# GCN layer with batch and layer norm, then two gated relational layers

A Trainium2 kernel in raw Bass, and a series of changes to it. Each change is traced through the code, then its result is given.

The block runs a graph convolution with batch norm, Gelu, a residual and layer norm, followed by two gated relational convolutions over N = 625 nodes, handled as five chunks of 125. The tensor engine takes many operands split into high and low parts: the scalar engine rounds most high parts, and the vector engine (the pool engine for `root1`) subtracts the high part to get the low part. Relational weights are built from `basis` parts loaded through a four-slot ring, accumulated in two `psW` banks, merged by `w_first` and `w_merge`, and split by `w_high` and `w_low`. The other products rotate through the four `psM` banks, handed over by `main_full`, `free_act` and `free_dve`, while `psE` holds the edge windows and later the transposed chunks. Counting semaphores such as `root_hi`, `w_both`, `w_hi`, `t_hi`, `t_ready` and `basis_used` order the engines.

## The inputs

The reference program's inputs, by name, type and shape:

~~~text
x: float32 [625, 512]
src: int32 [20625]
dst: int32 [20625]
edge_type_2: int32 [20625]
L0_gnn_W: float32 [512, 512]
L0_gnn_b: float32 [512]
L0_gnn_gamma: float32 [512]
L0_gnn_beta: float32 [512]
L1_gnn_basis1: float32 [30, 512, 512]
L1_gnn_att1: float32 [2, 30]
L1_gnn_gate_w1: float32 [2, 512, 1]
L1_gnn_root1: float32 [512, 512]
L1_gnn_bias1: float32 [512]
L1_gnn_basis2: float32 [30, 512, 512]
L1_gnn_att2: float32 [2, 30]
L1_gnn_gate_w2: float32 [2, 512, 1]
L1_gnn_root2: float32 [512, 512]
L1_gnn_bias2: float32 [512]
~~~

## The kernel

This version passes the check below. Parts that the changes do not touch are left out, as marked.

~~~python
import itertools
from contextlib import ExitStack
import numpy as np
import concourse.bass as bass
from concourse import mybir
F32 = mybir.dt.float32
F32R = mybir.dt.float32r
F16 = mybir.dt.float16
BF16 = mybir.dt.bfloat16
U16 = mybir.dt.uint16
I32 = mybir.dt.int32
ALU = mybir.AluOpType
ACT = mybir.ActivationFunctionType
AX = mybir.AxisListType
P = 128
N = 625
D = 512
E = 20625
NB = 30
R = 2
PC = 125
NC = N // PC
KC = D // P
N2 = N + 1
HALF = ((0, 320), (320, N2 - 320))
T = -(-E // P)
G = 6
NG = T // G
SG = 3
NW = T // SG
W = 16
WIN = R * W
BW = N - 1 + W
ROWS = T // 2
V_GATE, V_BIAS1, V_B, V_GAMMA, V_BETA, NV = 0, 2 * R, 2 * R + 1, 2 * R + 2, 2 * R + 3, 2 * R + 4
assert T == NG * G and T == 2 * ROWS and G == 2 * SG
KB = 16
MB = D // KB
CH = 8
SUB = 4
JB = MB // CH
BG = P // KB
RING = 4
OH = 3 * G
KEYS = NC * WIN
PLACES = PC + PC % 2
WBLK = 6
EPS = 1e-5
WIDE = PC // 16 * 16
SWAPPED = [i ^ 1 for i in range(32)]
FAR = 1024.0
ROUNDING = 1.5 * 2.0 ** 23
def gnn_block(nc, x, src, dst, etype, W0, b0, gamma, beta,
              basis1, att1, gate1, root1, bias1, basis2, att2, gate2, root2, bias2, out):
    ctx = ExitStack()
    def sem(name):
        return ctx.enter_context(nc.semaphore(name))
    def sb(name, shape, dt, scope=ctx):
        return scope.enter_context(nc.sbuf_tensor(name, shape, dt))
    def share(*phases):
        def length(tensors):
            return sum(int(np.prod(shape[1:])) * (2 if dt in (F16, BF16, U16) else 4) for _, shape, dt in tensors)
# ... lines 63 to 74 left out
    with ctx:
# ... lines 76 to 131 left out
        S = sb("S", [P, 2, 2, SUB, KB, R], F32)
# ... lines 133 to 146 left out
        psM = ctx.enter_context(nc.psum_tensor("psM", [P, 4, 512], F32))
        psE = ctx.enter_context(nc.psum_tensor("psE", [P, 2, 512], F32))
        psW = ctx.enter_context(nc.psum_tensor("psW", [P, 2, 512], F32))
# ... lines 150 to 199 left out
        AHEAD_OF_ATT = 2
        def use(name, by):
            uses[name] = len(releaser)
            releaser.append(by)
# ... lines 204 to 218 left out
        NBB = -(-NC * R * NC // 4)
        BB_STEPS = [[]] + [[b for b in (2 * i, 2 * i + 1) if b < NBB] for i in range(2 * KC - 1)]
# ... lines 221 to 231 left out
        ROWS_AT = {(0, 0): 0, (1, 0): 1}
        GATE_AT = {(0, 0): 0, (1, 0): 1}
        GATED = (range(0, HALF[0][1] // PC), range(HALF[0][1] // PC, NC))
# ... lines 235 to 248 left out
        def bank(name):
            return psM[:, uses[name] % 4, :]
        def wait_full(eng, name):
            eng.wait_ge(main_full, uses[name] + 1)
        def release(ins, name, by):
            assert releaser[uses[name]] == by
            ins.then_inc(free_act if by == "act" else free_dve, 1)
        def wait_free(pe, name):
            before = uses[name] - 4
            if before >= 0:
                by = releaser[before]
                pe.wait_ge(free_act if by == "act" else free_dve, releaser[:before + 1].count(by))
        def natural(ap):
            return ap.rearrange("p (k m) -> p m k", k=2 * KB)
        def in_q(ap):
            return ap.rearrange("p (m k) -> p m k", k=2 * KB)
        def q_as_natural(ap):
            return ap.rearrange("p (m k) -> p k m", k=2 * KB)
        def as_natural(ap):
            return ap.rearrange("p (k m) -> p k m", k=2 * KB)
        def bases(q):
            first = min(BG * q, NB - BG)
            return slice(first, first + BG)
        def own(q):
            return BG * q - bases(q).start
        SUMMED = (1, 2, 3)
        AT_ORDER = (1, 0, 2, 3, 4)
        def at_sums(c):
            at = SUMMED.index(c) * BW
            return oh_key[0:PC].rearrange("p t k -> p (t k)").bitcast(U16)[:, at:at + N2]
        def wait_at(eng, c):
            if c in SUMMED:
                eng.wait_ge(at_from_sum, SUMMED.index(c) + 1)
            else:
                eng.wait_ge(at_ready, [a for a in range(NC) if a not in SUMMED].index(c) + 1)
        FIRST_IN = 23
        GELU_FIRST = 2 * PC
        HALF_K = KC // 2
        def turned_from(i):
            what, c = turned[i]
            n = slice(c * PC, (c + 1) * PC)
            if what == "xT":
                return xT[:, :, n], bank(turned[i])[:, 0:KC * PC].rearrange("p (k n) -> p k n", k=KC)
            return w0T[:, c, :], bank(turned[i])
        def w_block(L, kc):
            b = L * KC + kc
            return w03[:, b % WBLK] if b % WBLK < 4 else w45[:, b % WBLK - 4]
        def w_full(pp, r):
            b = pp % WBLK
            return (w03_full[:, b] if b < 4 else w45_full[:, b - 4])[:, r, 1, :]
        def w_free(eng, pp):
            if pp == WBLK - 2:
                eng.wait_ge(adj_used, T)
            elif pp == WBLK - 1:
                eng.wait_ge(root_ready, KC)
            elif pp >= WBLK:
                eng.wait_ge(main_full, uses[("Z", 0, NC - 1, R - 1)] + 1)
        TURN_AT = {0: (AHEAD_OF_ATT,), 1: (AHEAD_OF_ATT + 1, NC - 1), 2: (NC, NC + 1), 3: (NC + 2, NC + 3)}
        XW_AT = (0, 0, 0, 0, 0, 1, 1, 2, 2, 3, 5, 5, 6, 8, 9, 9, 11, 11, 12, 13, 13, 14, 14, 15, 17, 18, 18)
        PARTS_AT = (0, 0, 0, 0, 2, 2, 4, 4, 6, 6, 6, 8, 8, 10, 12, 12, 12, 14, 14, 14, 16, 16, 18, 18, 18, 18, 20)
        MERGE_AT = 13
        MORE_AT = 20
        def edge_rows(eng, a, v, arrived):
            whole = E // (2 * P)
            eng.dma_start(rows_i[0:whole, a], v[0:whole * 2 * P].rearrange("(t h e) -> t h e", h=2, e=P)) \
                .then_inc(arrived, 16)
            eng.dma_start(rows_i[whole:ROWS, a].rearrange("t h e -> t (h e)")[:, 0:E - whole * 2 * P],
                          v[whole * 2 * P:E].rearrange("(t e) -> t e", t=1)).then_inc(arrived, 16)
        block = ctx.enter_context(nc.Block())
        @block.sync
        def _(sp):
            sp.wait_ge(rows_set, 3)
            edge_rows(sp, 1, dst, dst_in)
            for p in (slice(0, WIDE), slice(WIDE, PC)):
                sp.dma_start(xs[p], x.rearrange("(c p) o -> p c o", p=PC)[p]).then_inc(x_in, 16)
            for j in range(JB):
                sp.dma_start(w0_raw[32 * j:32 * j + 32], W0.rearrange("(k c j) o -> j k c o", k=2 * KB, c=KC)[j]) \
                    .then_inc(w0_in, 16)
            def load(n):
                L, c, q = n // (CH * SUB), n // SUB % CH, n % SUB
                if n >= RING:
                    sp.wait_ge(basis_used, n - RING + 1)
                rows = (basis1, basis2)[L][bases(q)].rearrange("b (k h c j) o -> c h (b k) (j o)", k=KB, h=2, c=KC)
                sp.dma_start(ring[:, n % RING].rearrange("p j o -> p (j o)"), rows[c // 2, c % 2]) \
                    .then_inc(basis_in[n % RING], 16)
# ... lines 334 to 339 left out
            for c in range(NC):
                sp.wait_ge(o_ready, c + 1)
                p = slice(0, WIDE)
                sp.dma_start(out.rearrange("(c p) o -> p c o", p=PC)[p, c], xs[p, c]).then_inc(out_done, 16)
            sp.wait_ge(out_done, 16 * 2 * NC)
        @block.gpsimd
        def _(pool):
            chained = [0]
            def link(ins):
                chained[0] += 1
                ins.then_inc(pchain, 1)
                pool.wait_ge(pchain, chained[0])
            at = E % P
            for a, value in enumerate((-1, N - 1, 0)):
                nc.gpsimd.memset(rows_i[64:ROWS, a, 1, at:], value).then_inc(rows_set, 1)
            pool.wait_ge(rows_set, 3)
            link(nc.gpsimd.memset(ident[:], 0.0))
# ... lines 357 to 386 left out
            def inverse_root(t, width, by=rstd_ready):
                nc.gpsimd.tensor_tensor(t, t, mhalf[0:t.shape[0], 0:width], ALU.pow).then_inc(by, 1)
# ... lines 389 to 407 left out
            def root1_low(k):
                pool.wait_ge(root_hi, k + 1)
                nc.gpsimd.tensor_tensor(in_q(root1_lo[:, k]), natural(root1_raw[:, k]), in_q(root1_hi[:, k].bitcast(F32)),
                                        ALU.subtract).then_inc(root_ready, 1)
# ... lines 412 to 436 left out
        def _(pe):
            last = [None]
            def mm3(o, l_hi, l_lo, r_hi, r_lo, start, stop):
                nc.tensor.matmul(o, l_hi, r_hi, start=start, stop=False)
                nc.tensor.matmul(o, l_hi, r_lo, start=False, stop=False)
                last[0] = nc.tensor.matmul(o, l_lo, r_hi, start=False, stop=stop)
            def done():
                last[0].then_inc(main_full, 1)
            def basis_part(n):
                cc, q = n // SUB, n % SUB
# ... lines 447 to 459 left out
            parts_done = [0]
            def basis_upto(n):
                for i in range(parts_done[0], n + 1):
                    basis_part(i)
                parts_done[0] = max(parts_done[0], n + 1)
            pe.wait_ge(consts, 4)
            def edges_turned(name, a):
                wait_free(pe, name)
                for h in range(2):
                    last[0] = nc.tensor.transpose(bank(name)[:, h:T:2], rows_f[:, a, h, :],
                                                  ident[0:ROWS, 0:ROWS])
                done()
# ... lines 472 to 482 left out
            def turn(i):
                what, c = turned[i]
                pe.wait_ge(x_in if what == "xT" else w0_in, 32 if what == "xT" else 16 * JB)
                wait_free(pe, (what, c))
                for k in range(KC):
# ... lines 488 to 494 left out
            def xw_part(i):
                c, k = i // KC, i % KC
                n = slice(c * PC, (c + 1) * PC)
                pe.wait_ge(in_turned, NC + 1 + k if c == 0 else NC + KC)
                if k == 0:
                    wait_free(pe, ("xw", c))
                last[0] = nc.tensor.matmul(bank(("xw", c))[0:PC, :], xT[:, k, n], w0T[:, k], start=(k == 0), stop=(k == KC - 1))
                if k == KC - 1:
                    done()
# ... lines 504 to 518 left out
            def xw_upto(n):
                for i in range(steps_done[0], n):
                    xw_part(i)
                steps_done[0] = max(steps_done[0], n)
# ... lines 523 to 561 left out
            def aggregate0(f, halves):
                for h in halves:
                    wait_free(pe, ("agg0", f, h))
                for s in range(NC):
                    pe.wait_ge(z_ready, s + 1)
                    for h in halves:
                        a, n = HALF[h]
                        for i in range(2):
                            last[0] = nc.tensor.matmul(bank(("agg0", f, h))[:, 0:n], z[:, i, s, f * P:(f + 1) * P],
                                                       AT[:, s, a:a + n], start=(s == 0 and i == 0),
                                                       stop=(s == NC - 1 and i == 1))
# ... lines 573 to 575 left out
            def counts_turned(step):
                for b in BB_STEPS[step]:
                    wait_free(pe, ("bb", b))
                    o = bank(("bb", b)).bitcast(BF16)
                    for i, q in enumerate(range(4 * b, min(4 * b + 4, NC * R * NC))):
                        d, t, s = q // (R * NC), q // NC % R, q % NC
                        last[0] = nc.tensor.transpose(o[0:PC, i * P:i * P + PC],
                                                      B[:, s, t, d * PC:(d + 1) * PC].bitcast(BF16),
                                                      ident16[0:PC, 0:PC])
# ... lines 585 to 587 left out
            for i, (c0, c1) in enumerate(((0, 4), (4, NC))):
                wait_free(pe, ("dinv", i))
                for c in range(c0, c1):
                    last[0] = nc.tensor.matmul(bank(("dinv", i))[:, (c - c0) * PC:(c - c0 + 1) * PC],
                                               ones_f[0:PC, :], diag[:, c, :], start=True, stop=True)
                done()
            basis_upto(FIRST_IN)
            for step in range(2):
                counts_turned(step)
            for f in range(1, KC):
                for h in range(2):
                    aggregate0(f, (h,))
                    counts_turned(2 * f + h)
                basis_upto((None, FIRST_IN + 2, FIRST_IN + 3, FIRST_IN + 5)[f])
            def way_back(f, c):
                pe.wait_ge(gelu_done, f + 1 + (f == KC - 1 and (c + 1) * PC > GELU_FIRST))
                if f == 0:
                    wait_free(pe, ("g", c))
                last[0] = nc.tensor.transpose(bank(("g", c))[0:PC, f * P:(f + 1) * P],
                                              hf[:, f, c * PC:(c + 1) * PC], ident[:])
                if f == KC - 1:
                    done()
            for f in range(KC):
                for c in range(NC - 1):
                    way_back(f, c)
            basis_upto(31)
            for f in range(KC):
                way_back(f, NC - 1)
            def x1_turns(c):
                pe.wait_ge(x1_ready, c + 1)
                if c >= 2:
                    pe.wait_ge(t_ready, c - 1)
                for k in range(KC):
                    b, at = (c % 2, k) if c else (k // HALF_K, k % HALF_K)
                    last[0] = nc.tensor.transpose(psE[:, b, at * PC:(at + 1) * PC], xs[:, c, k * P:(k + 1) * P],
                                                  ident[0:PC, 0:PC])
                last[0].then_inc(x1_turned, 1)
            def gate_rows_of(h):
                a, n = HALF[h]
                pe.wait_ge(gw_ready, 1)
                pe.wait_ge(t_ready, NC + (h + 1) * KC)
                wait_free(pe, ("gate_rows", h))
                for k in range(KC):
                    for i in range(2):
                        last[0] = nc.tensor.matmul(bank(("gate_rows", h))[0:2 * R, 0:n],
                                                   gw_hl[:, 1, k].rearrange("p i r -> p (i r)"),
                                                   h_hl[:, i, k, a:a + n], start=(k + i == 0),
                                                   stop=(k == KC - 1 and i == 1))
                done()
            def gates_turned(h):
                pe.wait_ge(gate_rows_ready, h + 1)
                wait_free(pe, ("gate", h))
                for i, d in enumerate(GATED[h]):
                    last[0] = nc.tensor.matmul(bank(("gate", h))[0:PC, R * i:R * i + R],
                                               gate_rows[:, d * PC:(d + 1) * PC], pair_sum[:], start=True, stop=True)
                done()
            def z_product(L, c, r, ks):
                hl = (hlT, h_hl)[L]
                n = slice(c * PC, (c + 1) * PC)
                if ks.start == 0:
                    wait_free(pe, ("Z", L, c, r))
                for k in ks:
                    pe.wait_ge(w_lo, R * (KC * L + k) + r + 1)
                    w = w_block(L, k)
                    mm3(bank(("Z", L, c, r))[0:PC, :], hl[:, 0, k, n], hl[:, 1, k, n], w[:, r, 0], w[:, r, 1],
                        k == 0, k == KC - 1)
                if ks.stop == KC:
                    done()
            x1_turns(0)
            basis_upto(32)
            pe.wait_ge(first_lo, 1)
            z_product(0, 0, 0, range(0, HALF_K))
            pe.wait_ge(t_ready, 1)
            z_product(0, 0, 0, range(HALF_K, KC - 1))
            z_product(0, 0, 1, range(0, KC - 1))
            x1_turns(1)
            for r in range(R):
                z_product(0, 0, r, range(KC - 1, KC))
            basis_upto(35)
            for c in range(1, NC):
                pe.wait_ge(t_ready, c + 1)
                for r in range(R):
                    z_product(0, c, r, range(KC))
                    if r == 0 and c + 1 < NC:
                        x1_turns(c + 1)
                    basis_upto(35 + 2 * (R * (c - 1) + r + 1))
            pe.wait_ge(root_ready, KC)
            for h, (a, n) in enumerate(HALF):
                for f in range(KC):
                    wait_free(pe, ("h", f, h))
                    for k in range(KC):
                        mm3(bank(("h", f, h))[:, 0:n], root1_hi[:, k, f * P:(f + 1) * P], root1_lo[:, k, f * P:(f + 1) * P],
                            hlT[:, 0, k, a:a + n], hlT[:, 1, k, a:a + n], k == 0, False)
                    for d in range(NC):
                        if f == 0 and h == 0:
                            pe.wait_ge(zg_ready, R * (d + 1))
                        for r in range(R):
                            at = (d * R + r) * N + a
                            for i in range(2):
                                last[0] = nc.tensor.matmul(bank(("h", f, h))[:, 0:n], zg[:, i, d, r, f * P:(f + 1) * P],
                                                           BB[:, at:at + n], start=False,
                                                           stop=(d == NC - 1 and r + i == 2))
                    done()
                    basis_upto((53, 55, 57, 59, 61, 63, 63, 63)[KC * h + f])
            for c in range(NC):
                for r in range(R):
                    if (c, r) in ROWS_AT:
                        gate_rows_of(ROWS_AT[c, r])
                    z_product(1, c, r, range(KC))
                    if (c, r) in GATE_AT:
                        gates_turned(GATE_AT[c, r])
            for c in range(NC):
                wait_free(pe, ("out", c))
# ... lines 701 to 706 left out
                for d in range(NC):
                    if c == 0:
                        pe.wait_ge(zg_ready, R * NC + R * (d + 1))
                    for r in range(R):
                        at = (d * R + r) * N + c * PC
                        for i in range(2):
                            last[0] = nc.tensor.matmul(bank(("out", c))[0:PC, :], BB[:, at:at + PC], zg[:, i, d, r, :],
                                                       start=False, stop=(d == NC - 1 and r + i == 2))
                done()
        @block.scalar
        def _(act):
# ... lines 718 to 724 left out
            def link(ins):
                chained[0] += 1
                ins.then_inc(achain, 1)
                act.wait_ge(achain, chained[0])
            def w_first(pp):
                act.wait_ge(basis_used, SUB * (2 * pp + 1))
                if pp:
                    act.wait_ge(w_merged, pp)
                for r in range(R):
                    nc.scalar.activation(half[:, r, :], psW[:, 0, :], ACT.Copy, scale=mask_h[:, r:r + 1]) \
                        .then_inc(w_half, 1)
            def w_high(pp):
                w_free(act, pp)
                for r in range(R):
                    act.wait_ge(w_both, R * pp + r + 1)
                    nc.scalar.activation(w_block(pp // KC, pp % KC)[:, r, 0, :], w_full(pp, r), ACT.Copy).then_inc(w_hi, 1)
# ... lines 741 to 751 left out
            def turned_out(i):
                wait_full(act, turned[i])
                to, ps = turned_from(i)
                nc.scalar.activation(to, ps, ACT.Copy).then_inc(free_act, 1)
                act.wait_ge(free_act, releaser[:uses[turned[i]] + 1].count("act"))
                act.sem_inc(in_turned, 1)
            def xw_out(c):
                wait_full(act, ("xw", c))
                release(nc.scalar.activation(xw[:, c, :], bank(("xw", c))[0:PC, :], ACT.Copy), ("xw", c), "act")
# ... lines 761 to 784 left out
            for c in range(NC):
                act.wait_ge(dinv_ready, 1 if c == 0 else 2)
                nc.scalar.activation(z[:, 0, c, :], xw[:, c, :], ACT.Copy, scale=dinv_p[:, c:c + 1]).then_inc(z_hi, 1)
            for i, (c0, c1) in enumerate(((0, 4), (4, NC))):
# ... lines 789 to 794 left out
            for f in range(KC + 1):
# ... lines 796 to 811 left out
                if f:
                    act.wait_ge(bn_ready, f)
                    for n in ((slice(0, GELU_FIRST), slice(GELU_FIRST, N)) if f == KC else (slice(0, N),)):
                        nc.scalar.activation(hf[:, f - 1, n], hf[:, f - 1, n], ACT.Gelu, bias=bn[:, 1, f - 1:f],
                                             scale=bn[:, 0, f - 1:f]).then_inc(gelu_done, 1)
            w_first(3)
            def root1_high(k):
                act.wait_ge(root1_in, 16 * KC * JB)
                wait_full(act, ("g", NC - 1))
                nc.scalar.activation(in_q(root1_hi[:, k]), natural(root1_raw[:, k]), ACT.Copy).then_inc(root_hi, 1)
            def x1_out(c):
                act.wait_ge(rstd_ready, KC + 1 + c)
                nc.scalar.activation(xs[:, c, :], x_sum[:, c, :], ACT.Identity, bias=lnm[:, 1, c:c + 1],
                                     scale=lrs[:, c:c + 1]).then_inc(x1_ready, 1)
            def x1_hi(c):
                act.wait_ge(x1_turned, c + 1)
                nc.scalar.activation(hlT[:, 0, :, c * PC:(c + 1) * PC],
                                     psE[:, c % 2, 0:KC * PC].rearrange("p (k n) -> p k n", k=KC),
                                     ACT.Copy).then_inc(t_hi, 1)
            act.wait_ge(free_act, releaser[:uses[("bb", NBB - 1)] + 1].count("act"))
            nc.scalar.activation(gate[:, 1, 0], mhalf[0:PC, 0:R], ACT.Sigmoid)
            act.wait_ge(x1_turned, 1)
            for k, ready in ((slice(0, HALF_K), first_hi), (slice(HALF_K, KC), t_hi)):
                nc.scalar.activation(hlT[:, 0, k, 0:PC],
                                     psE[:, k.start // HALF_K, 0:HALF_K * PC].rearrange("p (k n) -> p k n", k=HALF_K),
                                     ACT.Copy).then_inc(ready, 1)
            x1_out(1)
            w_high(3)
            def rows_out(h):
                a, n = HALF[h]
                wait_full(act, ("gate_rows", h))
                link(nc.scalar.activation(gate_rows[:, a:a + n], bank(("gate_rows", h))[0:2 * R, 0:n], ACT.Copy))
                act.sem_inc(free_act, 1)
                act.sem_inc(gate_rows_ready, 1)
            def gates_of(h):
                wait_full(act, ("gate", h))
                d = slice(GATED[h].start, GATED[h].stop)
                link(nc.scalar.activation(gate[:, 1, d].rearrange("p c r -> p (c r)"),
                                          bank(("gate", h))[0:PC, 0:R * len(GATED[h])], ACT.Sigmoid))
                act.sem_inc(free_act, 1)
                act.sem_inc(gate_ready, 1)
            def z_scaled(L, c, r):
                wait_full(act, ("Z", L, c, r))
                nc.scalar.activation(zg[:, 0, c, r, :], bank(("Z", L, c, r))[0:PC, :], ACT.Copy,
                                     scale=gate[:, L, c, r:r + 1]).then_inc(zg_hi, 1)
            x1_hi(1)
            x1_out(2)
            for c in range(NC):
                act.wait_ge(gate_dots, R * (c + 1))
# ... lines 861 to 863 left out
                if c == 1:
                    root1_high(0)
                elif c == 2:
                    root1_high(2)
                elif c == 3:
                    root1_high(3)
                elif c == 4:
                    w_high(5)
                z_scaled(0, c, 1)
                if c == 0:
                    w_first(4)
                elif c == 1:
                    root1_high(1)
                elif c == 2:
                    w_first(5)
                elif c == 3:
                    w_high(4)
                else:
                    w_first(6)
                if c + 2 < NC:
                    x1_hi(c + 2)
                if c + 3 < NC:
                    x1_out(c + 3)
            for h, (a, n) in enumerate(HALF):
                n = min(n, N - a)
                for f in range(KC):
                    i = KC * h + f
                    act.wait_ge(h_sum, i + 1)
                    nc.scalar.activation(h_hl[:, 0, f, a:a + n], h_full[:, 1, f, a:a + n], ACT.Relu).then_inc(t_hi, 1)
                    if i == 2:
                        w_high(6)
                        w_first(7)
# ... lines 896 to 909 left out
            for c in range(NC):
                p = slice(WIDE, PC)
                act.wait_ge(o_ready, c + 1)
                act.dma_start(out.rearrange("(c p) o -> p c o", p=PC)[p, c], xs[p, c]).then_inc(out_done, 16)
        @block.vector
        def _(dve):
            chained = [0]
            def link(ins):
                chained[0] += 1
                ins.then_inc(vchain, 1)
                dve.wait_ge(vchain, chained[0])
# ... lines 921 to 936 left out
            for i, op in enumerate((ALU.min, ALU.max)):
                last = v.tensor_reduce(mm[:, i, :], rows_f[:, 1], AX.X, op)
            last.then_inc(minmax_ready, 1)
            wait_full(dve, "minmax")
            for i, op in enumerate((ALU.min, ALU.max)):
                last = v.tensor_reduce(gmm[0:1, i, :], bank("minmax")[0:1, i * T:(i + 1) * T]
                                       .rearrange("p (g t) -> p g t", t=SG), AX.X, op)
            link(last)
            dve.sem_inc(free_dve, 1)
            dve.sem_inc(base_ready, 1)
# ... lines 947 to 968 left out
            link(v.scalar_tensor_tensor(out=key_pairs[:], in0=key[:].unsqueeze(2).broadcast_to(shape), scalar=FAR,
                                        in1=key2[:].unsqueeze(2).broadcast_to(shape), op0=ALU.mult, op1=ALU.add))
            def w_merge(pp):
                w_merge_first(pp)
                w_merge_rest(pp)
            def w_merge_first(pp):
                dve.wait_ge(w_half, R * (pp + 1))
                dve.wait_ge(basis_used, SUB * (2 * pp + 2))
                w_free(dve, pp)
                to, first, second = w_full(pp, 0), half[:, 0, :], psW[:, 1, :]
                if pp < KC:
                    to, first, second = in_q(to), natural(first), natural(second)
                v.scalar_tensor_tensor(out=to, in0=second, scalar=mask_h[:, 1:2], in1=first,
                                       op0=ALU.mult, op1=ALU.add).then_inc(w_both, 1)
            def w_merge_rest(pp):
                w_merge_second(pp)
                w_merge_swap(pp)
            def w_merge_second(pp):
                link(v.scalar_tensor_tensor(out=half[:, 1, :], in0=psW[:, 1, :], scalar=mask_h[:, 0:1],
                                            in1=half[:, 1, :], op0=ALU.mult, op1=ALU.add))
            def w_merge_swap(pp):
                to, swapped = w_full(pp, 1), half[:, 1, :]
                if pp < KC:
                    to, swapped = in_q(to), natural(swapped)
                link(v.stream_shuffle(to, swapped, SWAPPED))
                dve.sem_inc(w_both, 1)
                dve.sem_inc(w_merged, 1)
            def w_low(pp, types=range(R)):
                for r in types:
                    dve.wait_ge(w_hi, R * pp + r + 1)
                    upper, lower = (w_block(pp // KC, pp % KC)[:, r, i, :] for i in range(2))
                    v.tensor_tensor(lower, w_full(pp, r), upper.bitcast(F32), ALU.subtract).then_inc(w_lo, 1)
            def window_at(w):
                return nc.values_load(base_i[0:1, w:w + 1], engines=[mybir.EngineType.DVE], min_val=0, max_val=N - 1)
            def add_window(w, at):
                g, h = w // 2, w % 2
                if h == 0:
                    dve.wait_ge(adj_used, G * (g + 1))
                if w:
                    dve.wait_ge(win_added, w)
                to = B[:, :, :, bass.ds(at, W)]
                v.tensor_tensor(to, to, psE[0:PC, g % 2, h * KEYS:(h + 1) * KEYS]
                                .rearrange("p (c t w) -> p c t w", c=NC, t=R), ALU.add).then_inc(win_added, 1)
            def one_hots(out, pairs, first, n, width):
                pair = iota_f[:, 0:width].rearrange("p (k i) -> p k i", i=2)
                shape = [P, n, width // 2, 2]
                return v.tensor_tensor(out, pair.unsqueeze(1).broadcast_to(shape),
                                       pairs[:, first:first + n].unsqueeze(2).broadcast_to(shape), ALU.is_equal)
            late = []
            for g in range(NG):
# ... lines 1019 to 1023 left out
                one_hots(src.rearrange("p t (k i) -> p t k i", i=2), place_pairs, g * G, G, PLACES)
                first, second = (2 * (g - 2), 2 * (g - 2) + 1) if g >= 2 else (NW - 4, NW - 3)
                at = [window_at(first)] if g else []
                one_hots(oh_key[:, g * G % OH:g * G % OH + G].rearrange("p t (k i) -> p t k i", i=2), key_pairs, g * G, G, KEYS) \
                    .then_inc(key_ready, 1)
                if g:
                    at.append(window_at(second))
                if g < 2:
                    late += at
# ... lines 1033 to 1046 left out
            with dve.If(more > 0):
                ROUND = 9
# ... lines 1049 to 1051 left out
                with dve.Fori(0, more) as r:
# ... lines 1053 to 1067 left out
                    with dve.Fori(0, T) as t:
                        dve.wait_ge(round_step, (r + 1) * ROUND + 1)
                        v.tensor_scalar(oh_src[:, 0, 0:P], iota_f[:, 0:P], edgeT[:, 0, bass.ds(t, 1)], None, ALU.is_equal)
                        v.tensor_scalar(oh_key[:, 0, :], iota_f[:, 0:KEYS], key[:, bass.ds(t, 1)], None,
                                        ALU.is_equal).then_inc(gen_ready, 1)
                        at = nc.values_load(tile_i[0:1, bass.ds(t, 1)], engines=[mybir.EngineType.DVE], min_val=0,
                                            max_val=N - 1)
                        to = B[:, :, :, bass.ds(at, W)]
                        dve.wait_ge(gen_used, r * T + t + 1)
                        v.tensor_tensor(to, to, psE[0:PC, 0, 0:NC * WIN]
                                        .rearrange("p (c t w) -> p c t w", c=NC, t=R), ALU.add).then_inc(gen_added, 1)
                        dve.wait_ge(gen_added, r * T + t + 1)
            def counts_of(c):
                sums = at_sums(c) if c in SUMMED else AT[:, c]
                v.tensor_tensor(sums, B[:, c, 0, 0:N2], B[:, c, 1, 0:N2], ALU.add) \
                    .then_inc(at_sum if c in SUMMED else at_ready, 1)
            for c in (1, 2, 0, 3, 4):
                counts_of(c)
            w_merge_first(1)
            w_merge_second(1)
            wait_full(dve, "deg")
            link(v.tensor_copy(deg[:], bank("deg")[0:PC, 0:2 * NC:2]))
            dve.sem_inc(free_dve, 1)
            dve.sem_inc(deg_ready, 1)
            w_merge_swap(1)
            for c in range(NC):
                dve.wait_ge(dinv_ready, 1 if c == 0 else 2)
                dve.wait_ge(z_hi, c + 1)
                v.scalar_tensor_tensor(out=z[:, 1, c, :], in0=xw[:, c, :], scalar=dinv_p[:, c:c + 1],
                                       in1=z[:, 0, c, :].bitcast(F32), op0=ALU.mult, op1=ALU.subtract) \
                    .then_inc(z_ready, 1)
            dve.wait_ge(dinv_b_ready, 2)
            def bn_finish(f):
                e = slice(f, f + 1)
                dve.wait_ge(rstd_ready, f + 1)
                link(v.tensor_tensor(bn[:, 0, e], bn[:, 2, e], vecT[:, f, V_GAMMA:V_GAMMA + 1], ALU.mult))
                link(v.tensor_tensor(bn[:, 3, e], bn[:, 3, e], bn[:, 0, e], ALU.mult))
                v.tensor_tensor(bn[:, 1, e], bn[:, 3, e], vecT[:, f, V_BETA:V_BETA + 1], ALU.add).then_inc(bn_ready, 1)
            for f in range(KC):
                e = slice(f, f + 1)
                for h, (a, n) in enumerate(HALF):
# ... lines 1109 to 1111 left out
                    dve.sem_inc(free_dve, 1)
                    last = v.bn_stats(bst[:, f, h, :], hf[:, f, a:a + n])
                    if h == 0 and f:
                        bn_finish(f - 1)
                link(last)
                link(v.bn_aggr(bag[:, f, :], bst[:, f].rearrange("p h s -> p (h s)")))
                v.tensor_scalar(bn[:, 2, e], bag[:, f, 1:2], EPS, None, ALU.add).then_inc(var_ready, 1)
                if f == 0:
                    dve.wait_ge(vec_ready, 1)
                link(v.tensor_tensor(bn[:, 3, e], bag[:, f, 0:1], vecT[:, f, V_B:V_B + 1], ALU.add))
                link(v.tensor_tensor(bn[:, 3, e], vecT[:, f, V_B:V_B + 1], bn[:, 3, e], ALU.subtract))
                if f == 0:
                    w_low(0)
                elif f == 1:
                    w_merge(2)
                elif f == 2:
                    w_low(1)
            bn_finish(KC - 1)
            def statistics(c, full):
                link(v.bn_stats(lst[:, c, :], full))
                link(v.bn_aggr(lag[:, c, :], lst[:, c, :]))
            def variance(c):
                v.tensor_scalar(lrs[:, c:c + 1], lag[:, c, 1:2], EPS, None, ALU.add).then_inc(var_ready, 1)
            def normalise(c, full, ready):
                dve.wait_ge(rstd_ready, KC + NC + 1 + c)
                v.tensor_scalar(xs[:, c, :], full, lag[:, c, 0:1], lrs[:, c:c + 1], ALU.subtract, ALU.mult) \
                    .then_inc(ready, 1)
            def residual_sum(c):
                wait_full(dve, ("g", c))
                link(v.scalar_tensor_tensor(out=in_q(x_sum[:, c, :]), in0=natural(xs[:, c, :]), scalar=2.0,
                                            in1=in_q(bank(("g", c))[0:PC, :]), op0=ALU.mult, op1=ALU.add))
                dve.sem_inc(free_dve, 1)
            def x1_lo(c):
                dve.wait_ge(t_hi, c + 1)
                n = slice(c * PC, (c + 1) * PC)
                v.tensor_tensor(hlT[:, 1, :, n], psE[:, c % 2, 0:KC * PC].rearrange("p (k n) -> p k n", k=KC),
                                hlT[:, 0, :, n].bitcast(F32), ALU.subtract).then_inc(t_ready, 1)
            def spread_of(c, ahead=None):
                v.bn_stats(lst[:, c, :], x_sum[:, c, :]).then_inc(vchain, 1)
                chained[0] += 1
                known = chained[0]
                if ahead is not None:
                    ahead()
                dve.wait_ge(vchain, known)
                link(v.bn_aggr(lag[:, c, :], lst[:, c, :]))
                v.tensor_scalar(lnm[:, 0, c:c + 1], lag[:, c, 0:1], -1.0, None, ALU.mult)
                variance(c)
            def gates_dotted(c):
                dve.wait_ge(x1_ready, c + 1)
                for r in range(R):
                    link(v.scalar_tensor_tensor(out=products[0:PC], in0=xs[:, c, :], scalar=1.0, in1=gate_q[:, r],
                                                op0=ALU.mult, op1=ALU.mult, accum_out=gate[:, 0, c, r:r + 1]))
                    dve.sem_inc(gate_dots, 1)
            def z_part(L, c, r):
                dve.wait_ge(zg_hi, (L * NC + c) * R + r + 1)
                link(v.scalar_tensor_tensor(out=zg[:, 1, c, r, :], in0=bank(("Z", L, c, r))[0:PC, :],
                                            scalar=gate[:, L, c, r:r + 1], in1=zg[:, 0, c, r, :].bitcast(F32),
                                            op0=ALU.mult, op1=ALU.subtract))
                dve.sem_inc(free_dve, 1)
                dve.sem_inc(zg_ready, 1)
            def statistics_begun(c):
                v.bn_stats(lst[:, c, :], x_sum[:, c, :]).then_inc(vchain, 1)
                chained[0] += 1
                return chained[0]
            def spread_ended(c, known):
                dve.wait_ge(vchain, known)
                link(v.bn_aggr(lag[:, c, :], lst[:, c, :]))
                if c:
                    v.tensor_scalar(lnm[:, 0, c:c + 1], lag[:, c, 0:1], -1.0, None, ALU.mult)
                variance(c)
            w_low(2, (0,))
            residual_sum(0)
            known0 = statistics_begun(0)
            residual_sum(1)
            spread_ended(0, known0)
            known1 = statistics_begun(1)
            dve.wait_ge(rstd_ready, KC + 1)
            v.tensor_scalar(xs[:, 0, :], x_sum[:, 0, :], lag[:, 0, 0:1], lrs[:, 0:1], ALU.subtract, ALU.mult) \
                .then_inc(x1_ready, 1)
            w_low(2, (1,))
            spread_ended(1, known1)
            dve.wait_ge(free_act, releaser[:uses[("bb", NBB - 1)] + 1].count("act"))
            v.memset(hlT[:, :, :, N:N2].bitcast(F32), 0.0)
            for k, upper, lower in ((slice(0, HALF_K), (first_hi, 1), first_lo), (slice(HALF_K, KC), (t_hi, 1), t_ready)):
                dve.wait_ge(*upper)
                v.tensor_tensor(hlT[:, 1, k, 0:PC],
                                psE[:, k.start // HALF_K, 0:HALF_K * PC].rearrange("p (k n) -> p k n", k=HALF_K),
                                hlT[:, 0, k, 0:PC].bitcast(F32), ALU.subtract).then_inc(lower, 1)
            w_merge(3)
            residual_sum(2)
            w_low(3)
            residual_sum(3)
            residual_sum(4)
            x1_lo(1)
            spread_of(2)
            dve.wait_ge(gate_q_ready, R)
            gates_dotted(0)
            gw = vecT[:, :, V_GATE:V_GATE + 2 * R].rearrange("p k (l r) -> p l k r", l=2)
            link(v.tensor_copy(gw_hl[:, :, :, 0], gw))
            v.tensor_tensor(gw_hl[:, :, :, 1], gw, gw_hl[:, :, :, 0].bitcast(F32), ALU.subtract).then_inc(gw_ready, 1)
            for c in range(NC):
                dve.wait_ge(gate_ready, c + 1)
                dve.wait_ge(x1_ready, min(c + 2, NC))
                for r in range(R):
                    z_part(0, c, r)
                if c + 1 < NC:
                    gates_dotted(c + 1)
                if c == 1:
                    w_merge(4)
                elif c == 3:
                    w_merge(5)
                elif c == 4:
                    w_low(4)
                    w_low(5)
                if c + 2 < NC:
                    x1_lo(c + 2)
                if c + 3 < NC:
                    spread_of(c + 3)
                if c == 0:
                    for d in range(NC):
                        own_edge = BB[:, d * (R * NC + 1) * PC:(d * (R * NC + 1) + 1) * PC]
                        last = v.tensor_tensor(own_edge, own_edge.bitcast(F32), ident[0:PC, 0:PC], ALU.subtract)
                    link(last)
            for h, (a, n) in enumerate(HALF):
                n = min(n, N - a)
                for f in range(KC):
                    i = KC * h + f
# ... lines 1239 to 1249 left out
                    if i == 1:
                        w_merge(6)
                    if i == 3:
                        w_low(6)
                    if i == 5:
                        w_merge(7)
                    if i == 7:
                        w_low(7)
            for c in range(NC):
                dve.wait_ge(gate_ready, NC + 1 + (c in GATED[1]))
# ... lines 1260 to 1267 left out
            for c in range(NC):
                t = as_natural(res[:, c, :])
                link(v.tensor_tensor(t, q_as_natural(xs[:, c, :]),
                                     as_natural(bias2_b[:]), ALU.add))
                wait_full(dve, ("out", c))
# ... lines 1273 to 1279 left out
_INS = ["x", "src", "dst", "edge_type_2", "L0_gnn_W", "L0_gnn_b", "L0_gnn_gamma", "L0_gnn_beta",
        "L1_gnn_basis1", "L1_gnn_att1", "L1_gnn_gate_w1", "L1_gnn_root1", "L1_gnn_bias1",
        "L1_gnn_basis2", "L1_gnn_att2", "L1_gnn_gate_w2", "L1_gnn_root2", "L1_gnn_bias2"]
def kernel(**inputs):
# ... lines 1284 to 1287 left out
    for name in _INS:
        a = np.ascontiguousarray(inputs[name])
        arrays[f"in_{name}_dram"] = a
        args.append(nc.dram_tensor(f"in_{name}_dram", a.shape, mybir.dt.from_np(a.dtype), kind="ExternalInput").ap())
    out = nc.dram_tensor("out_0_dram", (N, D), F32, kind="ExternalOutput").ap()
# ... lines 1293 to 1296 left out
~~~

## The check

Each version is built for the chip and then run in the instruction-level simulator with its race detector on. The run must end, and the outputs must be finite and agree with the reference within bounds. A version can fail by a data race (a PSUM bank conflict among them), a semaphore race, a deadlock, NaN or inf, wrong values, a read of memory that it has not written, or a refusal by the build. The simulator fills memory that was never written with NaN and refuses most reads of bytes that still belong to an earlier tile.

## Change 1, to the kernel above

~~~diff
--- before.py
+++ after.py
@@ -610,9 +610,7 @@
             for f in range(KC):
                 for c in range(NC - 1):
                     way_back(f, c)
-            basis_upto(31)
-            for f in range(KC):
-                way_back(f, NC - 1)
+            basis_upto(30)
             def x1_turns(c):
                 pe.wait_ge(x1_ready, c + 1)
                 if c >= 2:
@@ -654,23 +652,26 @@
                 if ks.stop == KC:
                     done()
             x1_turns(0)
-            basis_upto(32)
+            basis_upto(31)
             pe.wait_ge(first_lo, 1)
             z_product(0, 0, 0, range(0, HALF_K))
             pe.wait_ge(t_ready, 1)
             z_product(0, 0, 0, range(HALF_K, KC - 1))
             z_product(0, 0, 1, range(0, KC - 1))
+            for f in range(KC):
+                way_back(f, NC - 1)
             x1_turns(1)
+            basis_upto(32)
             for r in range(R):
                 z_product(0, 0, r, range(KC - 1, KC))
-            basis_upto(35)
+            basis_upto(33)
             for c in range(1, NC):
                 pe.wait_ge(t_ready, c + 1)
                 for r in range(R):
                     z_product(0, c, r, range(KC))
                     if r == 0 and c + 1 < NC:
                         x1_turns(c + 1)
-                    basis_upto(35 + 2 * (R * (c - 1) + r + 1))
+                    basis_upto(33 + 2 * (R * (c - 1) + r + 1))
             pe.wait_ge(root_ready, KC)
             for h, (a, n) in enumerate(HALF):
                 for f in range(KC):
@@ -688,7 +689,7 @@
                                                            BB[:, at:at + n], start=False,
                                                            stop=(d == NC - 1 and r + i == 2))
                     done()
-                    basis_upto((53, 55, 57, 59, 61, 63, 63, 63)[KC * h + f])
+                    basis_upto((51, 55, 57, 59, 61, 63, 63, 63)[KC * h + f])
             for c in range(NC):
                 for r in range(R):
                     if (c, r) in ROWS_AT:
@@ -870,6 +871,12 @@
                 elif c == 4:
                     w_high(5)
                 z_scaled(0, c, 1)
+                if c == 1:
+                    root1_high(1)
+                if c + 2 < NC:
+                    x1_hi(c + 2)
+                if c + 3 < NC:
+                    x1_out(c + 3)
                 if c == 0:
                     w_first(4)
                 elif c == 1:
@@ -880,10 +887,6 @@
                     w_high(4)
                 else:
                     w_first(6)
-                if c + 2 < NC:
-                    x1_hi(c + 2)
-                if c + 3 < NC:
-                    x1_out(c + 3)
             for h, (a, n) in enumerate(HALF):
                 n = min(n, N - a)
                 for f in range(KC):
@@ -981,12 +984,8 @@
                 v.scalar_tensor_tensor(out=to, in0=second, scalar=mask_h[:, 1:2], in1=first,
                                        op0=ALU.mult, op1=ALU.add).then_inc(w_both, 1)
             def w_merge_rest(pp):
-                w_merge_second(pp)
-                w_merge_swap(pp)
-            def w_merge_second(pp):
                 link(v.scalar_tensor_tensor(out=half[:, 1, :], in0=psW[:, 1, :], scalar=mask_h[:, 0:1],
                                             in1=half[:, 1, :], op0=ALU.mult, op1=ALU.add))
-            def w_merge_swap(pp):
                 to, swapped = w_full(pp, 1), half[:, 1, :]
                 if pp < KC:
                     to, swapped = in_q(to), natural(swapped)
@@ -1083,13 +1082,11 @@
                     .then_inc(at_sum if c in SUMMED else at_ready, 1)
             for c in (1, 2, 0, 3, 4):
                 counts_of(c)
-            w_merge_first(1)
-            w_merge_second(1)
+            w_merge(1)
             wait_full(dve, "deg")
             link(v.tensor_copy(deg[:], bank("deg")[0:PC, 0:2 * NC:2]))
             dve.sem_inc(free_dve, 1)
             dve.sem_inc(deg_ready, 1)
-            w_merge_swap(1)
             for c in range(NC):
                 dve.wait_ge(dinv_ready, 1 if c == 0 else 2)
                 dve.wait_ge(z_hi, c + 1)
@@ -1190,6 +1187,7 @@
                 .then_inc(x1_ready, 1)
             w_low(2, (1,))
             spread_ended(1, known1)
+            residual_sum(2)
             dve.wait_ge(free_act, releaser[:uses[("bb", NBB - 1)] + 1].count("act"))
             v.memset(hlT[:, :, :, N:N2].bitcast(F32), 0.0)
             for k, upper, lower in ((slice(0, HALF_K), (first_hi, 1), first_lo), (slice(HALF_K, KC), (t_hi, 1), t_ready)):
@@ -1198,7 +1196,6 @@
                                 psE[:, k.start // HALF_K, 0:HALF_K * PC].rearrange("p (k n) -> p k n", k=HALF_K),
                                 hlT[:, 0, k, 0:PC].bitcast(F32), ALU.subtract).then_inc(lower, 1)
             w_merge(3)
-            residual_sum(2)
             w_low(3)
             residual_sum(3)
             residual_sum(4)
@@ -1216,6 +1213,10 @@
                     z_part(0, c, r)
                 if c + 1 < NC:
                     gates_dotted(c + 1)
+                if c + 2 < NC:
+                    x1_lo(c + 2)
+                if c + 3 < NC:
+                    spread_of(c + 3)
                 if c == 1:
                     w_merge(4)
                 elif c == 3:
@@ -1223,10 +1224,6 @@
                 elif c == 4:
                     w_low(4)
                     w_low(5)
-                if c + 2 < NC:
-                    x1_lo(c + 2)
-                if c + 3 < NC:
-                    spread_of(c + 3)
                 if c == 0:
                     for d in range(NC):
                         own_edge = BB[:, d * (R * NC + 1) * PC:(d * (R * NC + 1) + 1) * PC]
~~~

The change delays the last `way_back` chunk and several `basis_upto` steps on PE, moves `residual_sum(2)`, `x1_hi`, `x1_out`, `x1_lo` and `spread_of` earlier, and adds a `root1_high(1)` call. Two things are to be checked: whether each `root_hi` count awaited by `root1_low` means its `root1_hi` slice is finally written, and whether every `basis_used` wait in `w_first` and `w_merge` can be met.

`root1_high(k)` adds one to `root_hi` per call, and the pool engine's `root1_low(k)` waits `root_hi, k + 1` before reading `root1_hi[:, k]`. A count stands for its slice only if slices 0 to 3 are each written once, in order. At `c == 1` the scalar engine now issues `root1_high(0)`, the added `root1_high(1)`, and then `root1_high(1)` again from the kept `elif c == 1:` branch. The counts become 1, 2 and 3, while slice 2 is written only by `root1_high(2)` at `c == 2`.

Count 3 therefore releases `root1_low(2)` before that write. `root1_high(2)` waits only on `root1_in` and `main_full`, so its write and the pool engine's read of slice 2 are unordered. Slice 3 is released early in the same way by count 4, one round later.

The `basis_used` waits can be met. `w_first(6)` needs 52 parts, which `basis_upto(51)` gives after a tile that needs `z_scaled(0, 4, 1)`, issued ahead of `w_first(6)`; `basis_upto(63)` gives `w_merge(7)` its 64. The race on slice 2 remains, and `root1_lo` can be formed from unwritten bytes.

Verdict: it fails with a data race.

Result: the version failed with a data race.

~~~text
RaceCondition: Single-core race (core 0)
WRITE(root1_hi) without proper synchronization with prior op READ(root1_hi) which is Pool instruction #69, but this WRITE is only synchronized with Pool instructions through #68.
Prior Instruction I-309 :  PL TensorTensor wait:S[root_hi]>=3 out=[dt.float32r@root1_lo_set+1024:[[2048, 128], [1, 512]]] in=[dt.float32@root1_raw_set+1024:[[2048, 128], [1, 16], [16, 32]], dt.float32@root1_hi_set+1024:[[2048, 128], [1, 512]]] op=AluOpType.subtract  update:S[root_ready]++1
Current Instruction I-2410 : ACT Activation wait:S[main_full]>=50 out=[dt.float32r@root1_hi_set+1024:[[2048, 128], [1, 512]]] in=[dt.float32@root1_raw_set+1024:[[2048, 128], [1, 16], [16, 32]], 0, 1, 0] func=ActivationFunctionType.Copy  update:S[root_hi]++1
~~~

## Change 2, to the kernel above

~~~diff
--- before.py
+++ after.py
@@ -1083,13 +1083,11 @@
                     .then_inc(at_sum if c in SUMMED else at_ready, 1)
             for c in (1, 2, 0, 3, 4):
                 counts_of(c)
-            w_merge_first(1)
-            w_merge_second(1)
+            w_merge(1)
             wait_full(dve, "deg")
             link(v.tensor_copy(deg[:], bank("deg")[0:PC, 0:2 * NC:2]))
             dve.sem_inc(free_dve, 1)
             dve.sem_inc(deg_ready, 1)
-            w_merge_swap(1)
             for c in range(NC):
                 dve.wait_ge(dinv_ready, 1 if c == 0 else 2)
                 dve.wait_ge(z_hi, c + 1)
~~~

The change runs `w_merge_swap(1)` directly after `w_merge_second(1)`, before the vector engine waits for and copies `deg`, instead of after. Two things are to be checked: whether the storage behind `w_full(1, 1)` is free of other readers and writers at that earlier point, and whether `w_both` and `w_merged` still rise only once the shuffle has finished with `half[:, 1, :]`.

`w_full(1, 1)` is type 1 of block 1 in `w03_full`. Blocks are guarded by `w_free`, called once per merge in `w_merge_first`; its waits are for `pp` 4, 5 and 6 upward, so for `pp` 1 it passes at once, and `w_merge_first(1)` already writes type 0 of this block ahead of `deg`. Later users are counted: `w_high(1)` reads type 1 only at `w_both` 4, and `w_low(1)` overwrites it only at `w_hi` 4. The overtaken `deg` copy reads `bank("deg")` in `psM` and writes `deg`, neither of which the shuffle touches. The storage is free at the earlier point.

`w_merge_second(1)` ends in `link`, which waits on `vchain`, so `half[:, 1, :]` is complete before the shuffle reads it. The shuffle is itself inside `link`; only after that wait do `dve.sem_inc(w_both, 1)` and `dve.sem_inc(w_merged, 1)` run, taking them to 4 and 2. `w_first(2)` waits for `w_merged` 2 before it overwrites `half`. The shuffle waits on no other engine, so `deg_ready` is only delayed by it.

Verdict: it passes the check.

Result: the version passed the check.

## Change 3, to the kernel above

~~~diff
--- before.py
+++ after.py
@@ -618,8 +618,7 @@
                 if c >= 2:
                     pe.wait_ge(t_ready, c - 1)
                 for k in range(KC):
-                    b, at = (c % 2, k) if c else (k // HALF_K, k % HALF_K)
-                    last[0] = nc.tensor.transpose(psE[:, b, at * PC:(at + 1) * PC], xs[:, c, k * P:(k + 1) * P],
+                    last[0] = nc.tensor.transpose(psE[:, c % 2, k * PC:(k + 1) * PC], xs[:, c, k * P:(k + 1) * P],
                                                   ident[0:PC, 0:PC])
                 last[0].then_inc(x1_turned, 1)
             def gate_rows_of(h):
@@ -833,7 +832,7 @@
             act.wait_ge(x1_turned, 1)
             for k, ready in ((slice(0, HALF_K), first_hi), (slice(HALF_K, KC), t_hi)):
                 nc.scalar.activation(hlT[:, 0, k, 0:PC],
-                                     psE[:, k.start // HALF_K, 0:HALF_K * PC].rearrange("p (k n) -> p k n", k=HALF_K),
+                                     psE[:, 0, k.start * PC:k.stop * PC].rearrange("p (k n) -> p k n", k=HALF_K),
                                      ACT.Copy).then_inc(ready, 1)
             x1_out(1)
             w_high(3)
@@ -1120,12 +1119,10 @@
                     dve.wait_ge(vec_ready, 1)
                 link(v.tensor_tensor(bn[:, 3, e], bag[:, f, 0:1], vecT[:, f, V_B:V_B + 1], ALU.add))
                 link(v.tensor_tensor(bn[:, 3, e], vecT[:, f, V_B:V_B + 1], bn[:, 3, e], ALU.subtract))
-                if f == 0:
-                    w_low(0)
-                elif f == 1:
+                if f < 2:
+                    w_low(f)
+                if f == 2:
                     w_merge(2)
-                elif f == 2:
-                    w_low(1)
             bn_finish(KC - 1)
             def statistics(c, full):
                 link(v.bn_stats(lst[:, c, :], full))
@@ -1195,7 +1192,7 @@
             for k, upper, lower in ((slice(0, HALF_K), (first_hi, 1), first_lo), (slice(HALF_K, KC), (t_hi, 1), t_ready)):
                 dve.wait_ge(*upper)
                 v.tensor_tensor(hlT[:, 1, k, 0:PC],
-                                psE[:, k.start // HALF_K, 0:HALF_K * PC].rearrange("p (k n) -> p k n", k=HALF_K),
+                                psE[:, 0, k.start * PC:k.stop * PC].rearrange("p (k n) -> p k n", k=HALF_K),
                                 hlT[:, 0, k, 0:PC].bitcast(F32), ALU.subtract).then_inc(lower, 1)
             w_merge(3)
             residual_sum(2)
~~~

The change puts all four transposes of chunk 0 in bank 0 of `psE` instead of two per bank, and swaps the turns of `w_low(1)` and `w_merge(2)`. Two things are to be checked: whether the scalar and vector engines' accesses to chunk 0 in `psE` stay apart by bank or time, and whether `w_hi` can satisfy `w_low(1)` at `f == 1`.

`psE` is `[P, 2, 512]` in F32, so each middle index is one 2048-byte bank. All of chunk 0 now lies in bank 0: columns 0 to 249 for the first half and 250 to 499 for the second. The scalar engine copies the first half and raises `first_hi`, then copies the second half and raises `t_hi`. The vector engine's first subtraction waits for `first_hi` 1, and then reads columns 0 to 249.

At that moment the scalar engine may be reading columns 250 to 499 of the same bank on the same partitions. Of the two subtractions, `t_hi` holds back only the second, so nothing orders these two reads. The Trainium skill's PSUM page says that two engines on one bank and quadrant collide, reads against reads included, even at disjoint columns; the hardware does not arbitrate.

For `w_low(1)`, the awaited `w_hi` counts are 3 and 4. `w_high(1)` needs `w_both` 3 and 4, which `w_merge(1)`'s steps raise before this loop, so `w_merge(2)` supplies neither; the call of `w_high(1)` itself is in the lines left out. The unordered reads of bank 0 are a bank conflict.

Verdict: it fails with a data race.

Result: the version failed with a data race.

~~~text
PsumBankConflict: PSUM bank conflict (core 0): DVE READ(psE) and the earlier Activation READ(psE) both use PSUM bank 4, partitions 0-31, and nothing orders them: the earlier instruction is Activation instruction #77 and engine DVE is only synchronized with Activation instructions through #76. Two engines may not access one 2048-byte PSUM bank within the same 32-partition quadrant at the same time, reads included and whether or not their bytes overlap (here partitions 0-127 on Activation and 0-127 on DVE): the bank is one single-ported RAM per partition and the hardware does not arbitrate. On trn2 the NEFF runs to completion and NRT reports TRAINIUM_NC_ERROR_TYPE_PSUM_COLLISION (NRT_EXEC_COMPLETED_WITH_ERR, code 1004), a colliding read can return corrupted data and a colliding Activation or DVE write is mostly dropped; measured for every pairing of a PE write, an Activation read or write and a DVE read or write in one block, clean across quadrants and across banks. Order the two with a semaphore wait, or put them on different banks. (neuron-cc's scheduler fences such pairs, in a pass concourse does not run; Tile serializes the accesses to each PSUM bank.)
[cut]
~~~

## Change 4, on top of change 2

~~~diff
--- before.py
+++ after.py
@@ -610,9 +610,7 @@
             for f in range(KC):
                 for c in range(NC - 1):
                     way_back(f, c)
-            basis_upto(31)
-            for f in range(KC):
-                way_back(f, NC - 1)
+            basis_upto(30)
             def x1_turns(c):
                 pe.wait_ge(x1_ready, c + 1)
                 if c >= 2:
@@ -654,23 +652,26 @@
                 if ks.stop == KC:
                     done()
             x1_turns(0)
-            basis_upto(32)
+            basis_upto(31)
             pe.wait_ge(first_lo, 1)
             z_product(0, 0, 0, range(0, HALF_K))
             pe.wait_ge(t_ready, 1)
             z_product(0, 0, 0, range(HALF_K, KC - 1))
             z_product(0, 0, 1, range(0, KC - 1))
+            for f in range(KC):
+                way_back(f, NC - 1)
             x1_turns(1)
+            basis_upto(32)
             for r in range(R):
                 z_product(0, 0, r, range(KC - 1, KC))
-            basis_upto(35)
+            basis_upto(33)
             for c in range(1, NC):
                 pe.wait_ge(t_ready, c + 1)
                 for r in range(R):
                     z_product(0, c, r, range(KC))
                     if r == 0 and c + 1 < NC:
                         x1_turns(c + 1)
-                    basis_upto(35 + 2 * (R * (c - 1) + r + 1))
+                    basis_upto(33 + 2 * (R * (c - 1) + r + 1))
             pe.wait_ge(root_ready, KC)
             for h, (a, n) in enumerate(HALF):
                 for f in range(KC):
@@ -688,7 +689,7 @@
                                                            BB[:, at:at + n], start=False,
                                                            stop=(d == NC - 1 and r + i == 2))
                     done()
-                    basis_upto((53, 55, 57, 59, 61, 63, 63, 63)[KC * h + f])
+                    basis_upto((51, 55, 57, 59, 61, 63, 63, 63)[KC * h + f])
             for c in range(NC):
                 for r in range(R):
                     if (c, r) in ROWS_AT:
@@ -981,12 +982,8 @@
                 v.scalar_tensor_tensor(out=to, in0=second, scalar=mask_h[:, 1:2], in1=first,
                                        op0=ALU.mult, op1=ALU.add).then_inc(w_both, 1)
             def w_merge_rest(pp):
-                w_merge_second(pp)
-                w_merge_swap(pp)
-            def w_merge_second(pp):
                 link(v.scalar_tensor_tensor(out=half[:, 1, :], in0=psW[:, 1, :], scalar=mask_h[:, 0:1],
                                             in1=half[:, 1, :], op0=ALU.mult, op1=ALU.add))
-            def w_merge_swap(pp):
                 to, swapped = w_full(pp, 1), half[:, 1, :]
                 if pp < KC:
                     to, swapped = in_q(to), natural(swapped)
@@ -1188,6 +1185,7 @@
                 .then_inc(x1_ready, 1)
             w_low(2, (1,))
             spread_ended(1, known1)
+            residual_sum(2)
             dve.wait_ge(free_act, releaser[:uses[("bb", NBB - 1)] + 1].count("act"))
             v.memset(hlT[:, :, :, N:N2].bitcast(F32), 0.0)
             for k, upper, lower in ((slice(0, HALF_K), (first_hi, 1), first_lo), (slice(HALF_K, KC), (t_hi, 1), t_ready)):
@@ -1196,7 +1194,6 @@
                                 psE[:, k.start // HALF_K, 0:HALF_K * PC].rearrange("p (k n) -> p k n", k=HALF_K),
                                 hlT[:, 0, k, 0:PC].bitcast(F32), ALU.subtract).then_inc(lower, 1)
             w_merge(3)
-            residual_sum(2)
             w_low(3)
             residual_sum(3)
             residual_sum(4)
~~~

The change moves the last `way_back` chunk behind the first `z_product` parts, delays several `basis_upto` steps, moves `residual_sum(2)` earlier, and folds two helpers into `w_merge_rest`. Two things are to be checked: whether the last chunk of `hf` and its `bank` stay untouched until the delayed transposes, and whether PE can reach each `basis_used` count awaited by `w_first` and `w_merge`.

`way_back(3, 4)` waits for `gelu_done` 5, the last Gelu into `hf`. `root1_high` waits for `("g", NC - 1)` and so follows the moved transposes. `done()` order stays g0 to g4, Z000, Z001, matching `main_full`. With g0 at use u, g4 takes g0's bank, Z000 g1's and Z001 g2's, freed by `residual_sum(0)`, `(1)` and `(2)`. The half-finished Z sums and g4 sit in three different banks. Reaching g4 needs `first_lo`, `t_ready` 1 and `w_lo` 6, all raised before `residual_sum(4)` waits.

`load` shows that part n brings `basis_used` to n + 1. `w_merge(3)` needs 32, given after `x1_turns(0)`, whose `x1_ready` 1 precedes that merge. `w_first(4)`'s 36 follows `x1_turns(2)`, fed by `x1_out(2)` ahead of the scalar loop. `w_merge(4)`'s 40 and `w_first(5)`'s 44 follow `x1_turns(3)` and `x1_turns(4)`, fed in scalar rounds 0 and 1. `w_merge(5)`'s 48 needs `x1_hi(4)` from round 2.

`w_first(6)`'s 52 follows the first root tile, which needs `zg_ready` 10; `z_scaled(0, 4, 1)` precedes `w_first(6)`. From `basis_upto(55)` on, the schedule is unchanged and ends at 64.

Verdict: it passes the check.

Result: the version passed the check.
